# Expert stage start-up reworked: second index build split into parts, softmax-denominator product moved to another PSUM bank, Gelu table warm-up, last expert's weights taken later

A Trainium2 kernel in raw Bass, reviewed for correctness before it was run.

## The reference

~~~python
import numpy as np
import jax
import jax.numpy as jnp
def _softmax(x, axis=-1):
    return jax.nn.softmax(x, axis=axis)
def _gelu(x):
    return jax.nn.gelu(x, approximate=True)
def _silu(x):
    return jax.nn.silu(x)
def _sigmoid(x):
    return jax.nn.sigmoid(x)
def _layernorm(x, axis=-1, eps=1e-05):
    m = jnp.mean(x, axis=axis, keepdims=True)
    v = jnp.var(x, axis=axis, keepdims=True)
    return (x - m) / jnp.sqrt(v + eps)
def _scatter_add(tgt, idx, src, axis=0):
    return tgt.at[idx].add(src)
def _segment_sum(src, seg, n):
    return jax.ops.segment_sum(src, seg, n)
kernel_name = 'mk_audio_tower_d1_tok_audfeat512_r4_913191'
def setup_inputs(seed: int=0):
    np.random.seed(seed)
    _w = jnp.asarray
    def _rec_inputs():
        import jax
        import jax.numpy as jnp
        _rk = jax.random.key(seed)
        x = -0.000520686 + 1.00062 * jax.random.normal(jax.random.fold_in(_rk, 1), (16, 32, 750), jnp.float32)
        return x
    x = _rec_inputs()
    def _L0_tok_setup():
        import jax, jax.numpy as jnp
        import numpy as np
        ALPHA = 0.1
        def ewma(y, alpha=ALPHA):
            y_t = jnp.swapaxes(y, 0, 1)
            def step(carry, xt):
                c = alpha * xt + (1.0 - alpha) * carry
                return (c, c)
            _, out = jax.lax.scan(step, y_t[0], y_t[1:])
            out = jnp.concatenate([y_t[:1], out], axis=0)
            return jnp.swapaxes(out, 0, 1)
        key = jax.random.key(seed)
        k1, k2, k3, k4, k5 = jax.random.split(key, 5)
        B, C, T, D = (32, 32, 512, 128)
        x = jax.random.normal(k1, (B, C, T), dtype=jnp.float32)
        W_ve = jax.random.normal(k2, (D, C), dtype=jnp.float32) * (1.0 / np.sqrt(C))
        b_ve = jax.random.normal(k3, (D,), dtype=jnp.float32) * 0.01
        W_lin = jax.random.normal(k4, (D, D), dtype=jnp.float32) * (1.0 / np.sqrt(D))
        b_lin = jax.random.normal(k5, (D,), dtype=jnp.float32) * 0.01
        return {'x': x, 'W_ve': W_ve, 'b_ve': b_ve, 'W_lin': W_lin, 'b_lin': b_lin}
    _L0_tok_all = _L0_tok_setup()
    _L0_tok_in = {k: v for k, v in _L0_tok_all.items() if k in ('W_ve', 'b_ve', 'W_lin', 'b_lin')}
    del _L0_tok_all
    def _L0_attn_setup():
        import jax, jax.numpy as jnp
        import numpy as np
        import math
        HEADS = 8
        key = jax.random.key(seed)
        ks = jax.random.split(key, 9)
        B, T, E = (2, 512, 128)
        s = 1.0 / math.sqrt(E)
        return {'x': jax.random.normal(ks[0], (B, T, E), jnp.float32), 'wq': jax.random.normal(ks[1], (E, E), jnp.float32) * s, 'bq': jax.random.normal(ks[2], (E,), jnp.float32) * s, 'wk': jax.random.normal(ks[3], (E, E), jnp.float32) * s, 'bk': jax.random.normal(ks[4], (E,), jnp.float32) * s, 'wv': jax.random.normal(ks[5], (E, E), jnp.float32) * s, 'bv': jax.random.normal(ks[6], (E,), jnp.float32) * s, 'wg': jax.random.normal(ks[7], (E, E), jnp.float32) * s, 'bg': jax.random.normal(ks[8], (E,), jnp.float32) * s}
    _L0_attn_all = _L0_attn_setup()
    _L0_attn_in = {k: v for k, v in _L0_attn_all.items() if k in ('wq', 'bq', 'wk', 'bk', 'wv', 'bv', 'wg', 'bg')}
    del _L0_attn_all
    def _L0_ffn_setup():
        import jax, jax.numpy as jnp
        import numpy as np
        B, T, D = (4, 2048, 128)
        E, F, CAP = (8, 512, 1024)
        key = jax.random.key(seed)
        ks = jax.random.split(key, 6)
        s = 0.02
        return {'x': jax.random.normal(ks[0], (B, T, D), dtype=jnp.float32), 'Wr': jax.random.normal(ks[1], (D, E), dtype=jnp.float32) * s, 'W1': jax.random.normal(ks[2], (E, D, F), dtype=jnp.float32) * s, 'b1': jax.random.normal(ks[3], (E, F), dtype=jnp.float32) * s, 'W2': jax.random.normal(ks[4], (E, F, D), dtype=jnp.float32) * s, 'b2': jax.random.normal(ks[5], (E, D), dtype=jnp.float32) * s}
    _L0_ffn_all = _L0_ffn_setup()
    _L0_ffn_in = {k: v for k, v in _L0_ffn_all.items() if k in ('Wr', 'W1', 'b1', 'W2', 'b2')}
    del _L0_ffn_all
    return {'x': x, 'L0_tok_W_ve': _L0_tok_in['W_ve'], 'L0_tok_b_ve': _L0_tok_in['b_ve'], 'L0_tok_W_lin': _L0_tok_in['W_lin'], 'L0_tok_b_lin': _L0_tok_in['b_lin'], 'L0_attn_wq': _L0_attn_in['wq'], 'L0_attn_bq': _L0_attn_in['bq'], 'L0_attn_wk': _L0_attn_in['wk'], 'L0_attn_bk': _L0_attn_in['bk'], 'L0_attn_wv': _L0_attn_in['wv'], 'L0_attn_bv': _L0_attn_in['bv'], 'L0_attn_wg': _L0_attn_in['wg'], 'L0_attn_bg': _L0_attn_in['bg'], 'L0_ffn_Wr': _L0_ffn_in['Wr'], 'L0_ffn_W1': _L0_ffn_in['W1'], 'L0_ffn_b1': _L0_ffn_in['b1'], 'L0_ffn_W2': _L0_ffn_in['W2'], 'L0_ffn_b2': _L0_ffn_in['b2']}
def reference(x, L0_tok_W_ve, L0_tok_b_ve, L0_tok_W_lin, L0_tok_b_lin, L0_attn_wq, L0_attn_bq, L0_attn_wk, L0_attn_bk, L0_attn_wv, L0_attn_bv, L0_attn_wg, L0_attn_bg, L0_ffn_Wr, L0_ffn_W1, L0_ffn_b1, L0_ffn_W2, L0_ffn_b2):
    import jax
    import jax.numpy as jnp
    def _L0_tok_ref(x, W_ve, b_ve, W_lin, b_lin):
        import jax, jax.numpy as jnp
        import numpy as np
        ALPHA = 0.1
        def ewma(y, alpha=ALPHA):
            y_t = jnp.swapaxes(y, 0, 1)
            def step(carry, xt):
                c = alpha * xt + (1.0 - alpha) * carry
                return (c, c)
            _, out = jax.lax.scan(step, y_t[0], y_t[1:])
            out = jnp.concatenate([y_t[:1], out], axis=0)
            return jnp.swapaxes(out, 0, 1)
        xt = jnp.transpose(x, (0, 2, 1))
        B, T, C = xt.shape
        x_diff = jnp.concatenate([jnp.zeros((B, 1, C), dtype=xt.dtype), xt[:, 1:, :] - xt[:, :-1, :]], axis=1)
        x_emb = jnp.einsum('btc,dc->btd', x_diff, W_ve) + b_ve
        x_lr = ewma(x_emb)
        x_rl = jnp.flip(ewma(jnp.flip(x_emb, axis=1)), axis=1)
        x_smooth = (x_lr + x_rl) * 0.5
        return jnp.einsum('btd,ed->bte', x_smooth, W_lin) + b_lin
    def _L0_attn_ref(x, wq, bq, wk, bk, wv, bv, wg, bg):
        import jax, jax.numpy as jnp
        import numpy as np
        import math
        HEADS = 8
        B, T, E = x.shape
        H = HEADS
        D = E // H
        gammas = 1.0 - 2.0 ** (-5.0 - jnp.arange(H, dtype=jnp.float32))
        q = (x @ wq.T + bq).reshape(B, T, H, D)
        k = (x @ wk.T + bk).reshape(B, T, H, D)
        v = (x @ wv.T + bv).reshape(B, T, H, D)
        idx = jnp.arange(T)
        rel = idx[None, :] - idx[:, None]
        decay = jnp.where(rel[None] >= 0, gammas[:, None, None] ** rel[None].astype(jnp.float32), 0.0)
        scores = jnp.einsum('bihd,bjhd->bhij', q, k) / math.sqrt(D)
        scores = scores * decay[None]
        out = jnp.einsum('bhij,bjhd->bihd', scores, v).reshape(B, T, E)
        gate = jax.nn.silu(x @ wg.T + bg)
        return gate * out
    def _L0_ffn_ref(x, Wr, W1, b1, W2, b2):
        import jax, jax.numpy as jnp
        import numpy as np
        B, T, D = (4, 2048, 128)
        E, F, CAP = (8, 512, 1024)
        Bb, Tt, Dd = x.shape
        N = Bb * Tt
        C = min(CAP, N)
        x_flat = x.reshape(N, Dd)
        logits = x_flat @ Wr
        probs = jax.nn.softmax(logits, axis=0)
        vals, idx = jax.lax.top_k(probs.T, C)
        selected = x_flat[idx]
        h = jax.nn.gelu(jnp.einsum('ecd,edf->ecf', selected, W1) + b1[:, None, :], approximate=False)
        out_e = jnp.einsum('ecf,efd->ecd', h, W2) + b2[:, None, :]
        weighted = vals[..., None] * out_e
        output = jnp.zeros_like(x_flat).at[idx.reshape(-1)].add(weighted.reshape(-1, Dd))
        return output.reshape(Bb, Tt, Dd)
    h = _L0_tok_ref(x, L0_tok_W_ve, L0_tok_b_ve, L0_tok_W_lin, L0_tok_b_lin)
    h = h + _L0_attn_ref(_layernorm(h, axis=-1), L0_attn_wq, L0_attn_bq, L0_attn_wk, L0_attn_bk, L0_attn_wv, L0_attn_bv, L0_attn_wg, L0_attn_bg)
    h = h + _L0_ffn_ref(_layernorm(h, axis=-1), L0_ffn_Wr, L0_ffn_W1, L0_ffn_b1, L0_ffn_W2, L0_ffn_b2)
    return h
_drawn_inputs = setup_inputs
def setup_inputs(seed=0):
    import zlib
    import numpy as np
    out = dict(_drawn_inputs(seed))
    spreads = {}
    factors = {'L0_ffn_Wr': 64.0,
     'L0_ffn_W1': 64.0,
     'L0_ffn_b1': 200.0,
     'L0_ffn_W2': 64.0,
     'L0_ffn_b2': 200.0}
    for name, (base, spread) in spreads.items():
        noise = np.random.default_rng([zlib.crc32(name.encode()), seed]).standard_normal(out[name].shape)
        drawn = base * np.exp(spread * noise) if base else spread * noise
        out[name] = jnp.asarray(drawn.astype(out[name].dtype))
    for name, factor in factors.items():
        out[name] = (out[name] * factor).astype(out[name].dtype)
    return out
~~~

## The kernel before

This version passed the check below.

Parts that the change does not touch are left out, as marked.

~~~python
from contextlib import ExitStack
import numpy as np
import concourse.bass as bass
from concourse import mybir
F32 = mybir.dt.float32
BF16 = mybir.dt.bfloat16
I32 = mybir.dt.int32
U32 = mybir.dt.uint32
ALU = mybir.AluOpType
ACT = mybir.ActivationFunctionType
AX_X = mybir.AxisListType.X
B, CH, T, D = 16, 32, 750, 128
H, DH = 8, 16
C = 125
NC = T // C
HALF = NC // 2
N = B * T
E, F, CAP = 8, 512, 1024
FT = F // 128
G = CAP // 128
TILES = N // C
RUN = 4
RUNS = TILES // RUN
ROW = D + E + 2
MEAN_AT = D + E
RSTD_AT = D + E + 1
ALPHA = 0.1
EPS = 1e-5
ROUNDS = 16
DVE_PART = 500
HOT_PARTS = 3
BIG = 3e38
UNROLL = 4
class Item:
    def __init__(self, no, pair, slot):
        self.no, self.pair, self.slot = no, pair, slot
def item(no):
    return Item(no, no // 2, no % 2)
def early(it, n):
    return it is not None and isinstance(it.no, int) and it.no < n
BANKS = 4
ROW_BUFS = 3
SPLIT = 2 * D + 2 * DH
BLOCKS = 4
PER_BLOCK = B // BLOCKS
SMOOTH_AT = {PER_BLOCK * j - 6: j for j in range(2, BLOCKS)}
NORM_AT = {PER_BLOCK * j - 5: j for j in range(1, BLOCKS)}
VARIANCE_AT = {PER_BLOCK * j - 4: j for j in range(1, BLOCKS)}
POWER_AT = {PER_BLOCK * j - 3: j for j in range(1, BLOCKS)}
SPREAD_AT = {PER_BLOCK * j - 2: j for j in range(1, BLOCKS)}
# ... lines 51 to 75 left out
ORDER = unit_order()
AT = {u: k for k, u in enumerate(ORDER)}
UNITS = sorted({u for u, _ in ORDER if u[0] != "a"})
PAIRS = NC // 2
# ... lines 80 to 83 left out
CONSTS = {}
FIRST = D + CH + 1 + 1 + E + 128 + 128 + 1 + 4 + 128
def constants(lin_T=None, ve=None, lin_bias=None, router=None, projections=None):
# ... lines 87 to 92 left out
    parts = {
# ... lines 94 to 102 left out
        "projections": laid(projections, 4 * D),
        "ones": np.ones((128, 128)),
        "mask": ((p[:, None, None] >= i[None, None, :]) * gamma[None, ::DH, None] ** p[:, None, None]).reshape(128, H * C),
        "gate_decay": gamma[:, None] ** (-i[None, :]) / np.sqrt(DH),
# ... lines 107 to 119 left out
        "numbers": np.broadcast_to(np.concatenate([
            np.repeat(np.arange(128), RUN), np.repeat(np.arange(G), RUN),
            (np.arange(B)[None, :] * NC + np.arange(NC)[:, None]).reshape(-1)])[None, :],
            (128, (128 + G) * RUN + TILES)),
    }
    at = 0
# ... lines 126 to 131 left out
def program(nc, x, w1, b1, w2, b2, consts, bias_row, out):
    constants()
    rows_dram = nc.dram_tensor("rows_dram", (N, ROW), F32).ap()
# ... lines 135 to 138 left out
    with ExitStack() as ctx:
        def sb(name, shape, dt=F32):
            return ctx.enter_context(nc.sbuf_tensor(name, shape, dt))
        def psum(name, shape, dt=F32):
            return ctx.enter_context(nc.psum_tensor(name, shape, dt))
        def sem(name):
            return ctx.enter_context(nc.semaphore(name))
        cst = sb("cst", [128, consts.shape[1]])
        numbers16 = sb("numbers16", [128, (128 + G) * RUN + TILES], BF16)
        def const(name, rows=128):
            at, n = CONSTS[name]
# ... lines 150 to 154 left out
        def s1(name, shape, dt=F32):
            return stage1.enter_context(nc.sbuf_tensor(name, shape, dt))
# ... lines 157 to 195 left out
        def p1(name, shape):
            return stage1.enter_context(nc.psum_tensor(name, shape, F32))
# ... lines 198 to 662 left out
        def _(dve):
# ... lines 664 to 704 left out
            def first_roots():
                var = var_tok[:, :, :].rearrange("p c b -> p (c b)")
                dve.wait_ge(rooted, 1)
                dve.reciprocal(root_guess[:, :], root[:, :]).then_inc(root_stepped, 1)
                dve.wait_ge(root_stepped, 1)
                dve.scalar_tensor_tensor(root_step[:, 0, :], root_guess[:, :], -0.5, root_guess[:, :], ALU.mult,
# ... lines 711 to 831 left out
                    smooth_diff(j)
                if n in SPREAD_AT:
                    norm_rows(SPREAD_AT[n])
                if own is not None:
                    gated_out(own, 0)
                    low_scores(own, 2)
                if last is not None:
                    finish_rows(last)
                if j:
                    smooth_forward(j)
                if n in NORM_AT:
                    norm_products(NORM_AT[n])
                if own is not None:
                    gated_out(own, 1)
                if after is not None:
                    keys(after)
                    low_scores(after, 0)
                if j:
                    smooth_backward(j)
                if before is not None and not j:
                    norm_stats(before, 0)
                    norm_stats(before, 1)
                if own is not None:
                    gated_out(own, 2)
                if n in POWER_AT:
                    spread_rstd(POWER_AT[n])
            all_steps(step)
        stage1.close()
        def s2(name, shape, dt=F32):
            return ctx.enter_context(nc.sbuf_tensor(name, shape, dt))
        lg_rows = s2("lg_rows", [128, T])
        scratch = s2("scratch", [128, T])
        scratch_part = s2("scratch_part", [128, DVE_PART])
        scratch_act = s2("scratch_act", [128, T])
        scratch_act_part = s2("scratch_act_part", [128, T - DVE_PART])
        row_ends = s2("row_ends", [128, 2])
        ends = s2("ends", [1, 2, E])
        ends_all = s2("ends_all", [128, 2, E])
        ends_sel = s2("ends_sel", [128, 2, E])
        top_low = s2("top_low", [128, 2])
        neg_top = s2("neg_top", [128, 1 + E])
        exp_sum = s2("exp_sum", [128, 1])
        exp_sums = s2("exp_sums", [128, E])
        inv_sum = s2("inv_sum", [128, E])
        low = s2("low", [128, 1])
        width = [s2(f"width{k}", [128, 1]) for k in range(2)]
        thresholds = [s2(f"thresholds{k}", [128, 3]) for k in range(2)]
        not_left = s2("not_left", [128, 4])
        counts = s2("counts", [128, 2])
        sign_sums = s2("sign_sums", [128, 2])
        passed = s2("passed", [128, 3])
        n_passed = s2("n_passed", [128, 1])
        sure = s2("sure", [128, T])
        band = s2("band", [128, T])
        offsets = s2("offsets", [128, 2])
        sure_rank = s2("sure_rank", [128, T])
        band_rank = s2("band_rank", [128, T])
        place = s2("place", [128, T])
        place_tok = s2("place_tok", [C, E, TILES], I32)
        block_int = s2("block_int", [C, E, TILES], I32)
        slot_int = s2("slot_int", [C, E, TILES], I32)
        block16 = s2("block16", [C, E, TILES], BF16)
        slot16 = s2("slot16", [C, E, TILES], BF16)
        slot_hot = [s2(f"slot_hot{k}", [C, RUNS, 128, RUN], BF16) for k in range(2)]
        block_hot = s2("block_hot", [C, RUNS, G, RUN], BF16)
        block_val = [s2(f"block_val{k}", [C, RUNS, 2 * G, RUN], BF16) for k in range(2)]
        carrier = s2("carrier", [1, 1])
        idx_tile = s2("idx_tile", [128, G])
        idx = [s2(f"idx{k}", [128, G], U32) for k in range(2)]
        idx_add = [s2(f"idx_add{k}", [128, G], U32) for k in range(2)]
        taken = [s2(f"taken{k}", [128, G, ROW]) for k in range(2)]
        takenN = s2("takenN", [128, G, D])
        takenT = s2("takenT", [D, CAP])
        hidden = s2("hidden", [128, FT, CAP])
        weight_exp = s2("weight_exp", [128, G])
        weight = s2("weight", [128, G])
        y_sum = s2("y_sum", [128, G, D])
        y = [s2(f"y{k}", [128, G, D]) for k in range(2)]
        w1_sb = [s2(f"w1_sb{k}", [D, F]) for k in range(2)]
        w2_sb = [s2(f"w2_sb{k}", [128, FT, D]) for k in range(2)]
        b1_sb = [s2(f"b1_sb{k}", [128, FT]) for k in range(2)]
        b2_sb = [s2(f"b2_sb{k}", [128, D]) for k in range(2)]
        banks = [psum(f"bank2_{k}", [128, 512]) for k in range(8)]
        ps_idx, ps_T, ps_H, ps_slot, ps_Y = banks[0], banks[1:3], banks[3:5], banks[5], banks[6:8]
        turned = sem("turned")
        lg_copied = sem("lg_copied")
# ... lines 918 to 922 left out
        exp_done = sem("exp_done")
        exp_sums_done = sem("exp_sums_done")
        sums_spread = sem("sums_spread")
        inverse_done = sem("inverse_done")
        thresholds_set = sem("thresholds_set")
        counted_dve = sem("counted_dve")
# ... lines 929 to 938 left out
        hot_done = sem("hot_done")
        idx_ps = sem("idx_ps")
        idx_step = sem("idx_step")
        carried = sem("carried")
# ... lines 943 to 958 left out
        weights_in = [sem(f"weights_in{k}") for k in range(2)]
        def final(it, last):
            return last and it.slot == 1
        def parts(it, last):
            if final(it, last):
                return (0, 4, ps_Y[0]), (4, 6, ps_Y[1]), (6, 8, ps_T[0])
            return (0, 4, ps_Y[0]), (4, 8, ps_Y[1])
        def all_experts(eng, step):
            step(item(0), False)
            step(item(1), False)
            with eng.Fori(1, E // 2 - 1) as i:
                step(Item(i * 2, i, 0), False)
                step(Item(i * 2 + 1, i, 1), False)
            step(item(E - 2), True)
            step(item(E - 1), True)
        @block.sync
        def _(sp):
            def load(it):
                one = bass.ds(it.no, 1)
                got = weights_in[it.slot]
                if not early(it, 2):
                    sp.wait_ge(hidden_done, 8 * (it.no - 1))
                sp.dma_start(w1_sb[it.slot][:, :], w1[one].rearrange("a d f -> (a d) f")).then_inc(got, 16)
                sp.dma_start(b1_sb[it.slot][:, :], b1[one].rearrange("a (p t) -> (a p) t", t=FT)).then_inc(got, 16)
                if not early(it, 2):
                    sp.wait_ge(y_ps, 2 * (it.no - 1))
                sp.dma_start(w2_sb[it.slot][:, :, :], w2[one].rearrange("a (p t) d -> (a p) t d", t=FT)).then_inc(got, 16)
                if not early(it, 2):
                    sp.wait_ge(y_done, 2 * (it.no - 1))
                sp.dma_start(b2_sb[it.slot][:, :], b2[one].broadcast_to([128, D])).then_inc(got, 16)
            sp.wait_ge(logits_kept, B)
            load(item(0))
            load(item(1))
            with sp.Fori(1, E // 2) as i:
                load(Item(i * 2, i, 0))
                load(Item(i * 2 + 1, i, 1))
        @block.tensor
        def _(pe):
            def keep_warm(n, to, width=512):
                for k in range(n):
                    pe.matmul(to[:, 0:width], const("centre"), const("projections")[:, 0:width], start=True, stop=True)
            pe.wait_ge(logits_kept, B)
            for c in range(NC):
                m = pe.transpose(banks[c // HALF][:, chunk(c % HALF)], logits[:, c, :], ident[0:C, 0:C])
                if c % HALF == HALF - 1:
                    m.then_inc(turned, 1)
            keep_warm(2, banks[7])
            pe.wait_ge(dve_step, 2)
            for k in range(2):
                m = pe.transpose(banks[2][0:1, k * 128:(k + 1) * 128], row_ends[:, k:k + 1], ident)
            m.then_inc(ends_turned, 1)
            pe.wait_ge(ends_done, 2)
            pe.matmul(banks[3][:, 0:2 * E], const("ones")[0:1, :], ends[:, :, :].rearrange("p k e -> p (k e)"),
                      start=True, stop=True).then_inc(ends_spread, 1)
            keep_warm(1, banks[7])
            with pe.Fori(0, ROUNDS // UNROLL) as i:
                for j in range(UNROLL):
                    r = i * UNROLL + j
                    pe.wait_ge(thresholds_set, r + 1)
                    pe.matmul(banks[5][:, 0:3], const("same_expert"), const("sign_base"), start=True, stop=False,
                              skip_group_check=True)
                    keep_warm(5, banks[7], 128)
                    pe.wait_ge(counted_act, r + 1)
                    pe.matmul(banks[5][:, 1:3], const("same_expert"), sign_sums[:, :], start=False, stop=False,
                              skip_group_check=True)
                    pe.wait_ge(counted_dve, r + 1)
                    pe.matmul(banks[5][:, 0:2], const("same_twice"), counts[:, :], start=False, stop=True,
                              skip_group_check=True).then_inc(totals_done, 1)
                    keep_warm(2, banks[7], 128)
            keep_warm(6, banks[7])
            pe.wait_ge(rows_ranked, 1)
            pe.matmul(banks[4][:, 0:1], const("earlier_row"), sure_rank[:, T - 1:T], start=True, stop=True)
            pe.matmul(banks[4][:, 1:2], const("earlier_row"), band_rank[:, T - 1:T], start=True, stop=False,
                      skip_group_check=True)
            pe.matmul(banks[4][:, 1:2], const("same_expert"), sure_rank[:, T - 1:T], start=False, stop=True,
                      skip_group_check=True).then_inc(offsets_done, 1)
            keep_warm(3, banks[3])
            pe.wait_ge(place_done, 1)
            for c in range(NC):
                m = pe.transpose(banks[6 + c // 4][0:C, (c % 4) * 128:(c % 4 + 1) * 128], place[:, chunk(c)], ident)
                if c in (3, NC - 1):
                    m.then_inc(place_turned, 1)
            keep_warm(5, banks[3])
            def index(it):
                pe.wait_ge(idx_done, it.no)
                for t in range(TILES):
                    if t % (TILES // HOT_PARTS) == 0:
                        if early(it, 1) and t:
                            keep_warm(1, banks[3])
                        pe.wait_ge(hot_done, it.no * HOT_PARTS + t // (TILES // HOT_PARTS) + 1)
                    m = pe.matmul(ps_idx[:, 0:2 * G], slot_hot[it.slot][:, t // RUN, :, t % RUN],
                                  block_val[it.slot][:, t // RUN, :, t % RUN],
                                  start=(t == 0), stop=(t == TILES - 1))
                m.then_inc(idx_ps, 1)
            index(item(0))
            keep_warm(4, banks[3])
            pe.wait_ge(exp_sums_done, 1)
            pe.matmul(banks[4][:, 0:E], const("ones"), exp_sums[:, :], start=True, stop=True).then_inc(sums_spread, 1)
            keep_warm(8, banks[3])
            pe.wait_ge(inverse_done, 1)
            def step(it, last):
                def turn(k):
                    pe.wait_ge(taken_normed, it.no * 2 + k + 1)
                    pe.wait_ge(takenT_done, it.no * 2)
                    for g in range(4):
                        m = pe.transpose(ps_T[k][:, g * 128:(g + 1) * 128], takenN[:, 4 * k + g, :], ident)
                    m.then_inc(taken_turned, 1)
                turn(0)
                if not final(it, last):
                    index(Item(it.no + 1, it.pair + it.slot, 1 - it.slot))
                pe.wait_ge(weights_in[it.slot], it.pair * 64 + 64)
                def first_layer(k):
                    pe.wait_ge(takenT_done, it.no * 2 + k + 1)
                    for f in range(FT):
                        u = k * FT + f
                        pe.wait_ge(hidden_done, it.no * 8 + max(u - 1, 0))
                        pe.matmul(ps_H[u % 2][:, :], w1_sb[it.slot][:, f * 128:(f + 1) * 128],
                                  takenT[:, k * 512:(k + 1) * 512], start=True, stop=True).then_inc(hidden_ps, 1)
                def second_layer(lo, hi, ps):
                    pe.wait_ge(hidden_done, it.no * 8 + 4 + lo // 4 * 4)
                    pe.wait_ge(y_done, it.no * 2)
                    for g in range(lo, hi):
                        for f in range(FT):
                            m = pe.matmul(ps[:, (g - lo) * D:(g - lo + 1) * D], hidden[:, f, g * 128:(g + 1) * 128],
                                          w2_sb[it.slot][:, f, :], start=(f == 0), stop=(f == FT - 1),
                                          skip_group_check=True)
                    m.then_inc(y_ps, 1)
                first, *rest = parts(it, last)
                if not early(it, 1):
                    turn(1)
                first_layer(0)
                if early(it, 1):
                    turn(1)
                second_layer(*first)
                first_layer(1)
                for part in rest:
                    second_layer(*part)
            all_experts(pe, step)
        @block.scalar
        def _(act):
            with act.Fori(0, ROUNDS // UNROLL) as i:
                for j in range(UNROLL):
                    r = i * UNROLL + j
                    act.wait_ge(thresholds_set, r + 1)
                    act.activation(scratch_act[:, :], lg_rows[:, :], ACT.Sign, bias=thresholds[j % 2][:, 2:3], scale=-1.0,
                                   accum_out=sign_sums[:, 1:2])
                    act.activation(scratch_act_part[:, :], lg_rows[:, DVE_PART:T], ACT.Sign, bias=thresholds[j % 2][:, 1:2],
                                   scale=-1.0, accum_out=sign_sums[:, 0:1]).then_inc(counted_act, 1)
            act.wait_ge(top_done, 1)
            act.wait_ge(counted_act, ROUNDS)
            act.activation(scratch_act[:, :], lg_rows[:, :], ACT.Exp, bias=neg_top[:, 0:1],
                           accum_out=exp_sum[:, :]).then_inc(exp_done, 1)
            def normalise(it, k):
                act.wait_ge(taken_in[it.slot][k], it.pair * 64 + 64)
                act.wait_ge(taken_turned, it.no * 2)
                for g in range(4 * k, 4 * k + 4):
                    i = act.activation(takenN[:, g, :], taken[it.slot][:, g, 0:D], ACT.Identity,
                                       bias=taken[it.slot][:, g, MEAN_AT:MEAN_AT + 1],
                                       scale=taken[it.slot][:, g, RSTD_AT:RSTD_AT + 1])
                i.then_inc(taken_normed, 1)
            def weights_of(it, groups=slice(0, G)):
                for half in range(groups.start // 4, groups.stop // 4):
                    act.wait_ge(taken_in[it.slot][half], it.pair * 64 + 64)
                act.wait_ge(weight_done, it.no)
                act.activation(weight_exp[:, groups],
                               taken[it.slot][:, groups, bass.ds(it.no + D, 1)].rearrange("p g a -> p (g a)"),
                               ACT.Exp, bias=neg_top[:, bass.ds(it.no + 1, 1)]
                               ).then_inc(half_weights if groups.stop < G else weight_step, 1)
            def step(it, last):
                def copy_turned(k):
                    act.wait_ge(taken_turned, it.no * 2 + k + 1)
                    act.wait_ge(hidden_ps, it.no * 8)
                    act.copy(takenT[:, k * 512:(k + 1) * 512], ps_T[k][:, :]).then_inc(takenT_done, 1)
                def gelus(k):
                    for f in range(FT):
                        u = k * FT + f
                        act.wait_ge(hidden_ps, it.no * 8 + u + 1)
                        act.activation(hidden[:, f, k * 512:(k + 1) * 512], ps_H[u % 2][:, :], ACT.Gelu,
                                       bias=b1_sb[it.slot][:, f:f + 1]).then_inc(hidden_done, 1)
                if early(it, 1):
                    normalise(it, 0)
                copy_turned(0)
                if early(it, 1):
                    weights_of(it, slice(0, 4))
                act.wait_ge(weights_in[it.slot], it.pair * 64 + 64)
                act.wait_ge(y_ps, it.no * 2)
                if not early(it, 1):
                    copy_turned(1)
                gelus(0)
                if early(it, 1):
                    normalise(it, 1)
                    copy_turned(1)
                gelus(1)
                if early(it, 1):
                    weights_of(it, slice(4, G))
                if not final(it, last):
                    after = Item(it.no + 1, it.pair + it.slot, 1 - it.slot)
                    normalise(after, 0)
                    normalise(after, 1)
                    weights_of(after)
            all_experts(act, step)
        @block.gpsimd
        def _(pool):
            last_token = pool.to_reg(N - 1)
            def carry_waits(count):
                pool.wait_ge(carried, count)
                pool.tensor_tensor(carrier[:, :], const("ones")[0:1, 0:1], const("ones")[0:1, 0:1],
                                   ALU.mult).then_inc(carried, 1)
            def take(it):
                pool.wait_ge(idx_done, it.no + 1)
                if not early(it, 2):
                    pool.wait_ge(taken_normed, it.no * 2 - 2)
                    pool.wait_ge(weight_step, it.no - 1)
                carry_waits(0 if early(it, 1) else it.no * 3 - 2)
                for g in range(G):
                    pool.indirect_dma_start(
                        out=taken[it.slot][:, g, :], out_offset=None, in_=rows_dram[:, :],
                        in_offset=bass.IndirectOffsetOnAxis(ap=idx[it.slot][:, g:g + 1], axis=0),
                        bounds_check=last_token, oob_is_err=False).then_inc(taken_in[it.slot][g // 4], 16)
            for k in range(ROW_BUFS):
                pool.wait_ge(rows_out[k], 16 * len(range(k, B, ROW_BUFS)))
                pool.wait_ge(h2_out[k], 16 * len(range(k, B, ROW_BUFS)))
            take(item(0))
            def step(it, last):
                if not final(it, last):
                    after = Item(it.no + 1, it.pair + it.slot, 1 - it.slot)
                    take(after)
                for k, (lo, hi, _) in enumerate(parts(it, last)):
                    pool.wait_ge(y_done, it.no * 2 + k + 1)
                    if k == 0:
                        pool.wait_ge(added[1 - it.slot], (it.pair + it.slot) * 128)
                    carry_waits(it.no * 3 + k + (1 if final(it, last) else 2))
                    for g in range(lo, hi):
                        pool.indirect_dma_start(
                            out=out_rows[:, :], out_offset=bass.IndirectOffsetOnAxis(ap=idx_add[it.slot][:, g:g + 1], axis=0),
                            in_=y[it.slot][:, g, :], in_offset=None, bounds_check=last_token, oob_is_err=True,
                            compute_op=ALU.add).then_inc(added[it.slot], 16)
            all_experts(pool, step)
            for k in range(2):
                pool.wait_ge(added[k], E // 2 * 128)
        @block.vector
        def _(dve):
            dve.tensor_copy(numbers16[:, :], const("numbers"))
            for k in range(2):
                dve.wait_ge(turned, k + 1)
                dve.tensor_copy(lg_rows[:, k * HALF * C:(k + 1) * HALF * C], banks[k][:, 0:HALF * C]
                                ).then_inc(lg_copied, 1)
            dve.wait_ge(lg_copied, 2)
# ... lines 1207 to 1209 left out
            for k, op in enumerate((ALU.max, ALU.min)):
                dve.tensor_reduce(ends[:, k, :], banks[2][0:1, k * 128:(k + 1) * 128].rearrange("p (b e) -> p e b", e=E),
                                  AX_X, op).then_inc(ends_done, 1)
            dve.wait_ge(ends_spread, 1)
            dve.tensor_copy(ends_all[:, :, :].rearrange("p k e -> p (k e)"), banks[3][:, 0:2 * E]).then_inc(dve_step, 1)
            dve.wait_ge(dve_step, 3)
            dve.tensor_tensor(ends_sel[:, :, :], ends_all[:, :, :],
                              const("expert_of").unsqueeze(1).broadcast_to([128, 2, E]), ALU.mult).then_inc(dve_step, 1)
            dve.tensor_scalar(neg_top[:, 1:1 + E], ends_all[:, 0, :], -1.0, None, ALU.mult)
            dve.wait_ge(dve_step, 4)
            dve.tensor_reduce(top_low[:, :], ends_sel[:, :, :], AX_X, ALU.add).then_inc(dve_step, 1)
            dve.wait_ge(dve_step, 5)
            dve.tensor_scalar(neg_top[:, 0:1], top_low[:, 0:1], -1.0, None, ALU.mult).then_inc(top_done, 1)
            dve.tensor_tensor(width[1][:, :], top_low[:, 0:1], top_low[:, 1:2], ALU.subtract).then_inc(dve_step, 1)
            dve.tensor_copy(low[:, :], top_low[:, 1:2])
# ... lines 1225 to 1239 left out
            with dve.Fori(0, ROUNDS // UNROLL) as i:
                for j in range(UNROLL):
# ... lines 1242 to 1250 left out
                    dve.wait_ge(totals_done, r + 1)
                    dve.tensor_scalar(passed[:, :], banks[5][:, 0:3], float(2 * (N - CAP)), None, ALU.is_le, ALU.add,
                                      accum_out=n_passed[:, :]).then_inc(round_step, 1)
                    dve.wait_ge(round_step, r * 4 + 3)
# ... lines 1255 to 1262 left out
            dve.scalar_tensor_tensor(band[:, :], lg_rows[:, :], low[:, 0:1], sure[:, :], ALU.is_ge,
                                     ALU.subtract).then_inc(dve_step, 1)
            ones = const("ones")[:, 0:1].broadcast_to([128, T])
            dve.tensor_tensor_scan(sure_rank[:, :], ones, sure[:, :], 0.0, ALU.mult, ALU.add)
            dve.wait_ge(dve_step, 10)
            dve.tensor_tensor_scan(band_rank[:, :], ones, band[:, :], 0.0, ALU.mult, ALU.add).then_inc(rows_ranked, 1)
            dve.wait_ge(offsets_done, 1)
            dve.tensor_copy(offsets[:, :], banks[4][:, 0:2]).then_inc(dve_step, 1)
            dve.wait_ge(dve_step, 11)
            dve.scalar_tensor_tensor(sure_rank[:, :], sure_rank[:, :], offsets[:, 0:1], sure[:, :], ALU.add, ALU.mult)
# ... lines 1273 to 1277 left out
            def split_places(lo, hi, step):
                for k, (first, last) in enumerate(((0, 4), (4, NC))):
                    dve.wait_ge(place_turned, k + 1)
                    dve.tensor_copy(place_tok[:, lo:hi, first * B:last * B],
                                    banks[6 + k][0:C, 0:(last - first) * 128].rearrange("p (t e) -> p e t", e=E)[:, lo:hi, :]
                                    ).then_inc(split_step, 1)
                mine = slice(lo, hi)
# ... lines 1285 to 1295 left out
            at += G * RUN
            tile_nos = numbers16[0:C, at:at + TILES].rearrange("p (u t) -> p u t", t=RUN).unsqueeze(2)
            def hot(it, ks=range(HOT_PARTS)):
                mine = bass.ds(it.no, 1)
                if early(it, 2):
                    slots = slot16[:, mine, :].rearrange("p a (u t) -> p (a u) t", t=RUN).unsqueeze(2)
                else:
                    own = ps_slot[0:C, it.slot * TILES:(it.slot + 1) * TILES]
                    slots = own.rearrange("p (u t) -> p u t", t=RUN).unsqueeze(2)
                blocks = block16[:, mine, :].rearrange("p a (u t) -> p (a u) t", t=RUN).unsqueeze(2)
                if 0 in ks:
                    dve.wait_ge(hot_done, it.no * HOT_PARTS)
                    if not early(it, 2):
                        dve.tensor_copy(own, slot16[:, mine, :].rearrange("p a t -> p (a t)")).then_inc(slots_kept, 1)
                    dve.tensor_tensor(block_hot[:, :, :, :], block_nos.broadcast_to([C, RUNS, G, RUN]),
                                      blocks.broadcast_to([C, RUNS, G, RUN]), ALU.is_equal).then_inc(hot_step, 1)
                    if not early(it, 2):
                        dve.wait_ge(idx_ps, it.no - 1)
                    dve.wait_ge(hot_step, it.no + 1)
                    dve.tensor_scalar(block_val[it.slot][:, :, 0:G, :], block_hot[:, :, :, :], const("partition", C), None,
                                      ALU.mult)
                    dve.tensor_tensor(block_val[it.slot][:, :, G:2 * G, :], block_hot[:, :, :, :],
                                      tile_nos.broadcast_to([C, RUNS, G, RUN]), ALU.mult)
                n = RUNS // HOT_PARTS
                if not early(it, 2):
                    dve.wait_ge(slots_kept, it.no - 1)
                for k in ks:
                    runs = slice(k * n, (k + 1) * n)
                    dve.tensor_tensor(slot_hot[it.slot][:, runs, :, :], slot_nos.broadcast_to([C, n, 128, RUN]),
                                      slots[:, runs].broadcast_to([C, n, 128, RUN]), ALU.is_equal).then_inc(hot_done, 1)
            def list_out(it):
                dve.wait_ge(idx_ps, it.no + 1)
                dve.tensor_scalar(idx_tile[:, :], ps_idx[:, G:2 * G], float(C), None, ALU.mult).then_inc(idx_step, 1)
                if not early(it, 2):
                    for half in range(2):
                        dve.wait_ge(taken_in[it.slot][half], it.pair * 64)
                    dve.wait_ge(idx_kept, it.no - 1)
                dve.wait_ge(idx_step, it.no + 1)
                dve.tensor_tensor(idx[it.slot][:, :], idx_tile[:, :], ps_idx[:, 0:G], ALU.add).then_inc(idx_done, 1)
            split_places(0, 1, 0)
            hot(item(0))
            list_out(item(0))
            split_places(1, E, 4)
            dve.wait_ge(exp_done, 1)
            dve.tensor_scalar(exp_sums[:, :], const("expert_of"), exp_sum[:, 0:1], None, ALU.mult).then_inc(exp_sums_done, 1)
            dve.wait_ge(sums_spread, 1)
            dve.reciprocal(inv_sum[:, :], banks[4][:, 0:E]).then_inc(inverse_done, 1)
            hot(item(1))
            def step(it, last):
                if not final(it, last):
                    after = Item(it.no + 1, it.pair + it.slot, 1 - it.slot)
                    list_out(after)
                if not last:
                    hot(Item(it.no + 2, it.pair + 1, it.slot), (0,))
                def weights(groups):
                    return dve.tensor_scalar(weight[:, groups], weight_exp[:, groups], inv_sum[:, bass.ds(it.no, 1)], None,
                                             ALU.mult)
                dve.wait_ge(y_done, it.no * 2)
                if early(it, 1):
                    dve.wait_ge(half_weights, 1)
                    weights(slice(0, 4)).then_inc(half_scaled, 1)
                else:
                    dve.wait_ge(weight_step, it.no + 1)
                    weights(slice(0, G)).then_inc(weight_done, 1)
                if not early(it, 2):
                    dve.wait_ge(added[it.slot], it.pair * 128)
                dve.wait_ge(idx_done, it.no + 1)
                dve.tensor_copy(idx_add[it.slot][:, :], idx[it.slot][:, :]).then_inc(idx_kept, 1)
                for k, (lo, hi, ps) in enumerate(parts(it, last)):
                    if early(it, 1) and k:
                        dve.wait_ge(weight_step, 1)
                        weights(slice(4, G)).then_inc(weight_done, 1)
                    dve.wait_ge(y_ps, it.no * 2 + k + 1)
                    dve.tensor_tensor(y_sum[:, lo:hi, :], ps[:, 0:(hi - lo) * D].rearrange("p (g d) -> p g d", d=D),
                                      b2_sb[it.slot][:, :].unsqueeze(1).broadcast_to([128, hi - lo, D]), ALU.add
                                      ).then_inc(y_step, 1)
                    dve.wait_ge(y_step, it.no * 2 + k + 1)
                    if early(it, 1) and k == 0:
                        dve.wait_ge(half_scaled, 1)
                    else:
                        dve.wait_ge(weight_done, it.no + 1)
                    dve.tensor_tensor(y[it.slot][:, lo:hi, :], y_sum[:, lo:hi, :],
                                      weight[:, lo:hi].unsqueeze(2).broadcast_to([128, hi - lo, D]), ALU.mult
                                      ).then_inc(y_done, 1)
                    if not last:
                        hot(Item(it.no + 2, it.pair + 1, it.slot), (k + 1,))
            all_experts(dve, step)
_INS = ["x", "L0_ffn_W1", "L0_ffn_b1", "L0_ffn_W2", "L0_ffn_b2"]
def kernel(**inputs):
    import concourse.bacc as bacc
    from concourse.bass_utils import run_bass_kernel_spmd
    nc = bacc.Bacc("TRN2", target_bir_lowering=False, num_devices=1)
    data = {name: np.ascontiguousarray(inputs[name]) for name in _INS}
    data["L0_ffn_W1"] = np.ascontiguousarray(
        data["L0_ffn_W1"].reshape(E, D, 128, FT).transpose(0, 1, 3, 2).reshape(E, D, F))
# ... lines 1391 to 1397 left out
    for name, a in data.items():
        arrays[f"in_{name}"] = a
        args.append(nc.dram_tensor(f"in_{name}", a.shape, mybir.dt.from_np(a.dtype), kind="ExternalInput").ap())
    args.append(nc.dram_tensor("out", (B, T, D), F32, kind="ExternalOutput").ap())
# ... lines 1402 to 1405 left out
~~~

## The change

The change shortens the start of the expert stage. The second expert's index matmuls begin as soon as each third of its one-hot matrix is ready. The softmax denominator is computed inside step 0 in `banks[5]`, so the tensor engine need not wait for the reciprocal before the first expert. A one-column Gelu on `neg_top` loads the activation table ahead of the first real Gelu. The last expert's exponential weights move between its two Gelu halves, and the clock-warming matmuls are resized to 128 columns.

~~~diff
--- before.py
+++ after.py
@@ -870,8 +870,9 @@
         ends_sel = s2("ends_sel", [128, 2, E])
         top_low = s2("top_low", [128, 2])
         neg_top = s2("neg_top", [128, 1 + E])
         exp_sum = s2("exp_sum", [128, 1])
+        gelu_table = s2("gelu_table", [128, 1])
         exp_sums = s2("exp_sums", [128, E])
         inv_sum = s2("inv_sum", [128, E])
         low = s2("low", [128, 1])
         width = [s2(f"width{k}", [128, 1]) for k in range(2)]
@@ -1038,34 +1039,41 @@
                 m = pe.transpose(banks[6 + c // 4][0:C, (c % 4) * 128:(c % 4 + 1) * 128], place[:, chunk(c)], ident)
                 if c in (3, NC - 1):
                     m.then_inc(place_turned, 1)
             keep_warm(5, banks[3])
-            def index(it):
+            def index(it, ks=range(HOT_PARTS)):
+                n = TILES // HOT_PARTS
                 pe.wait_ge(idx_done, it.no)
-                for t in range(TILES):
+                for t in range(ks.start * n, ks.stop * n):
                     if t % (TILES // HOT_PARTS) == 0:
                         if early(it, 1) and t:
-                            keep_warm(1, banks[3])
+                            keep_warm(2, banks[3], 128)
                         pe.wait_ge(hot_done, it.no * HOT_PARTS + t // (TILES // HOT_PARTS) + 1)
                     m = pe.matmul(ps_idx[:, 0:2 * G], slot_hot[it.slot][:, t // RUN, :, t % RUN],
                                   block_val[it.slot][:, t // RUN, :, t % RUN],
                                   start=(t == 0), stop=(t == TILES - 1))
-                m.then_inc(idx_ps, 1)
+                if ks.stop == HOT_PARTS:
+                    m.then_inc(idx_ps, 1)
             index(item(0))
-            keep_warm(4, banks[3])
-            pe.wait_ge(exp_sums_done, 1)
-            pe.matmul(banks[4][:, 0:E], const("ones"), exp_sums[:, :], start=True, stop=True).then_inc(sums_spread, 1)
-            keep_warm(8, banks[3])
-            pe.wait_ge(inverse_done, 1)
+            keep_warm(14, banks[3], 128)
+            index(item(1), range(0, 1))
+            keep_warm(4, banks[3], 128)
+            index(item(1), range(1, 2))
+            keep_warm(1, banks[3], 128)
             def step(it, last):
                 def turn(k):
                     pe.wait_ge(taken_normed, it.no * 2 + k + 1)
                     pe.wait_ge(takenT_done, it.no * 2)
                     for g in range(4):
                         m = pe.transpose(ps_T[k][:, g * 128:(g + 1) * 128], takenN[:, 4 * k + g, :], ident)
                     m.then_inc(taken_turned, 1)
                 turn(0)
-                if not final(it, last):
+                if early(it, 1):
+                    index(item(1), range(2, HOT_PARTS))
+                    pe.wait_ge(exp_sums_done, 1)
+                    pe.matmul(banks[5][:, 0:E], const("ones"), exp_sums[:, :], start=True, stop=True
+                              ).then_inc(sums_spread, 1)
+                elif not final(it, last):
                     index(Item(it.no + 1, it.pair + it.slot, 1 - it.slot))
                 pe.wait_ge(weights_in[it.slot], it.pair * 64 + 64)
                 def first_layer(k):
                     pe.wait_ge(takenT_done, it.no * 2 + k + 1)
@@ -1139,24 +1147,28 @@
                     normalise(it, 0)
                 copy_turned(0)
                 if early(it, 1):
                     weights_of(it, slice(0, 4))
+                    act.activation(gelu_table[:, :], neg_top[:, 0:1], ACT.Gelu)
                 act.wait_ge(weights_in[it.slot], it.pair * 64 + 64)
                 act.wait_ge(y_ps, it.no * 2)
                 if not early(it, 1):
                     copy_turned(1)
                 gelus(0)
                 if early(it, 1):
                     normalise(it, 1)
                     copy_turned(1)
+                if final(it, last):
+                    weights_of(it)
                 gelus(1)
                 if early(it, 1):
                     weights_of(it, slice(4, G))
                 if not final(it, last):
                     after = Item(it.no + 1, it.pair + it.slot, 1 - it.slot)
                     normalise(after, 0)
                     normalise(after, 1)
-                    weights_of(after)
+                    if not last:
+                        weights_of(after)
             all_experts(act, step)
         @block.gpsimd
         def _(pool):
             last_token = pool.to_reg(N - 1)
@@ -1337,15 +1349,16 @@
             list_out(item(0))
             split_places(1, E, 4)
             dve.wait_ge(exp_done, 1)
             dve.tensor_scalar(exp_sums[:, :], const("expert_of"), exp_sum[:, 0:1], None, ALU.mult).then_inc(exp_sums_done, 1)
-            dve.wait_ge(sums_spread, 1)
-            dve.reciprocal(inv_sum[:, :], banks[4][:, 0:E]).then_inc(inverse_done, 1)
             hot(item(1))
             def step(it, last):
                 if not final(it, last):
                     after = Item(it.no + 1, it.pair + it.slot, 1 - it.slot)
                     list_out(after)
+                if early(it, 1):
+                    dve.wait_ge(sums_spread, 1)
+                    dve.reciprocal(inv_sum[:, :], banks[5][:, 0:E]).then_inc(inverse_done, 1)
                 if not last:
                     hot(Item(it.no + 2, it.pair + 1, it.slot), (0,))
                 def weights(groups):
                     return dve.tensor_scalar(weight[:, groups], weight_exp[:, groups], inv_sum[:, bass.ds(it.no, 1)], None,
~~~

## The check

The check is the build for the chip, then a run in the instruction-level simulator with its race detector on. The run must end, and the outputs must be finite and agree with the reference within bounds. The ways it can end:

A. it passes
B. a data race: two accesses to the same memory (SBUF, PSUM or DRAM) that nothing orders, a PSUM bank conflict among them
C. a semaphore race: a wait that different increments can meet, or an increment or clear that is not ordered with a wait and can change what the wait sees
D. deadlock or hang: instructions wait on each other for ever, whether the build finds the cycle, the simulator stops, or the run times out
E. NaN or inf turns up in an output or on the way
F. wrong values: finite, but they differ from the reference by more than the check allows
G. a read of memory that was never written or still holds another tile's data, or an access out of bounds
H. the build refuses the kernel: no space, an operand or instruction that the hardware rules do not allow, or a check of the builder such as low-precision accumulation
I. the chip stops the program with an error

## The review, before the run

**Index split.** `n` = 96 // 3 = 32. For item 1 the three calls wait for `hot_done` >= 4, 5 and 6, which `hot(item(1))` supplies. `start` is set only at t = 0 and `stop` only at t = 95. `idx_ps` rises once, to 2, which `list_out(item(1))` awaits. `pe.wait_ge(idx_done, it.no)` means item 0's list has been read out of `ps_idx` before the overwrite. The matmuls and transposes in between go to banks 3 and 1, so the open group in bank 0 keeps its bits. Safe.

**Deadlock.** DVE runs `hot(item(1))` without `sums_spread`, so the tensor engine gets counts 4 to 6. It then issues the sums product before `weights_in`, and DVE waits for `sums_spread` only after `list_out(item(1))`. No cycle.

**Dropped `pe.wait_ge(inverse_done, 1)`.** It protected bank 4, which is `ps_H[1]`. The sums no longer use that bank, and its earlier offsets were read before `place_done`. Banks 6 and 7, read by `split_places`, are covered because `hot_done` >= 4 comes after those reads. Safe.

**Dropped DVE `sums_spread` wait before `hot(item(1))`.** It also ordered the `block16` and `slot16` writes before their reads. `hot(item(0))` reads `block16` directly after `split_places(0, 1, 0)`, and its `hot_done` wait is for zero. The unshown tail of `split_places` must therefore already wait for its own writes. Safe by inference.

**`inv_sum` read by `weights`.** Nothing waits for `inverse_done` any more. `hot(item 2, (0,))` waits for `hot_step` >= 3, raised by a DVE instruction later than the reciprocal. The kernel already lets a later increment cover earlier work, as with `block_val` under `hot_done`. Ordered.

**Bank 5, the least trusted place.** `ps_slot` is `banks[5]`. Three of the accesses there in step 0 matter here:
- The tensor engine writes columns 0:8, and DVE waits for `sums_spread`. This pair is ordered.
- `dve.reciprocal(inv_sum[:, :], banks[5][:, 0:E])` reads columns 0:8 on 128 partitions.
- `hot(Item(2, 1, 0), (0,))` runs `dve.tensor_copy(own, ...)`, with `own = ps_slot[0:C, 0:96]`. It overwrites columns 0:8 on 125 partitions.

The only wait between the last two is `dve.wait_ge(hot_done, 6)`. Count 6 was raised by `hot(item(1))`, before the reciprocal was issued, so it proves nothing about the reciprocal. The `slots_kept` and `hot_step` waits come after the copy. The write after read rests on DVE program order alone.

Elsewhere the kernel does not rely on that. `idx_kept` exists only to order DVE's read of `idx` before DVE's rewrite. `wait_ge(y_done, it.no * 2)` guards `weight` in the same way. `carried`, `counted_act` at `ROUNDS` and the separate scratch tiles avoid same-engine overwrites. Real values would probably be right, since the read leads the write in one pipeline. A detector that requires completion order would report the pair.

**Last expert's weights.** Steps 0 to 5 make the weights of items 1 to 6, step 6 skips, and step 7 makes item 7. `weight_step` reaches 8, which DVE awaits. `weights_of(7)` needs `weight_done` >= 7, from DVE step 6. `taken_in[1]` reaches 256. `gelus(0)` of step 7 needs nothing from DVE step 7. Safe.

**Gelu warm-up.** `neg_top` is ordered by `top_done`. `gelu_table` is written once and never read, and its input is finite. It adds four bytes per partition before padding, so space is not a concern.

**Builder checks.** **Group check.** The sums product starts a fresh group in a bank whose earlier groups used `skip_group_check`. Small risk.

**Numerics.** The same products and reciprocal are computed, so values should not move.

Chances: A 0.35, B 0.57, C 0.01, D 0.02, E 0.005, F 0.015, G 0.01, H 0.015, I 0.005.

Forecast: B

## The result

The version failed with a data race.

~~~text
RaceCondition: Single-core race (core 0)
WRITE(bank2_5) without proper synchronization with prior op READ(bank2_5) which is DVE instruction #646, but this WRITE is only synchronized with DVE instructions through #644.
Prior Instruction I-7265 : DVE Reciprocal wait:S[sums_spread]>=1 out=[dt.float32@inv_sum_set:[[8, 128], [1, 8]]] in=[dt.float32@bank2_5_set:[[512, 128], [1, 8]]]  update:S[inverse_done]++1
Current Instruction I-7267 : DVE TensorCopy wait:S[hot_done]>=6 out=[dt.float32@bank2_5_set:[[512, 125], [1, 96]]] in=[dt.bfloat16@slot16_set+192:[[768, 125], [1, 96]]]  update:S[slots_kept]++1
  F
~~~

## The repair

A later version passed the same check. Against the failing version:

~~~diff
--- before.py
+++ after.py
@@ -1352,18 +1352,19 @@
             dve.tensor_scalar(exp_sums[:, :], const("expert_of"), exp_sum[:, 0:1], None, ALU.mult).then_inc(exp_sums_done, 1)
             hot(item(1))
             def step(it, last):
                 if not final(it, last):
                     after = Item(it.no + 1, it.pair + it.slot, 1 - it.slot)
                     list_out(after)
                 if early(it, 1):
                     dve.wait_ge(sums_spread, 1)
                     dve.reciprocal(inv_sum[:, :], banks[5][:, 0:E]).then_inc(inverse_done, 1)
+                    dve.wait_ge(inverse_done, 1)
                 if not last:
                     hot(Item(it.no + 2, it.pair + 1, it.slot), (0,))
                 def weights(groups):
                     return dve.tensor_scalar(weight[:, groups], weight_exp[:, groups], inv_sum[:, bass.ds(it.no, 1)], None,
                                              ALU.mult)
                 dve.wait_ge(y_done, it.no * 2)
                 if early(it, 1):
                     dve.wait_ge(half_weights, 1)
                     weights(slice(0, 4)).then_inc(half_scaled, 1)
~~~

## Why

**The fault.** The change moved the softmax denominator from `banks[4]` to `banks[5]`, and `banks[5]` is also `ps_slot`, which the vector engine itself writes. In step 0 the vector engine now issues, in this order:

1. `list_out(item(1))`, which ends with the write of `idx` and its `idx_done` increment.
2. `dve.reciprocal(inv_sum[:, :], banks[5][:, 0:E]).then_inc(inverse_done, 1)`, which reads columns 0:8 on 128 partitions.
3. `hot(Item(2, 1, 0), (0,))`. Item 2 is not `early(it, 2)`, so the first engine instruction is `dve.tensor_copy(own, ...)`. With slot 0, `own` is `ps_slot[0:C, 0:96]`, that is columns 0:96 on 125 partitions.

The copy overwrites all eight columns that the reciprocal reads, on 125 of its 128 partitions. The only wait between the two is `dve.wait_ge(hot_done, it.no * HOT_PARTS)`, which is 2 × 3 = 6. Items 0 and 1 each raise `hot_done` three times, so 6 is reached by `hot(item(1))`, before the reciprocal is issued. The `slots_kept` and `hot_step` waits follow the copy.

**The message.** Both printed instructions match: a Reciprocal on `sums_spread` >= 1 reading `[[512, 128], [1, 8]]`, and a TensorCopy on `hot_done` >= 6 writing `[[512, 125], [1, 96]]`. The read is DVE #646 and the write is ordered only through #644.

If the numbers count engine instructions one by one, #645 is the `idx` addition and #644 the `idx_tile` product. `list_out` waits for the latter with `dve.wait_ge(idx_step, it.no + 1)`. That would be the latest DVE completion the engine had waited for.

**Why the earlier version was clean.** There the reciprocal read `banks[4]`. The next writer of that bank in the code shown is the tensor engine through `ps_H[1]`, held back by `pe.wait_ge(inverse_done, 1)`. The change removed that wait, correctly for bank 4. But the next writer of the new bank is the vector engine, and it received no wait in exchange. `inverse_done` was still raised, with no waiter left in the lines shown.

**The repair.** Its single new line, `dve.wait_ge(inverse_done, 1)`, stands between the reciprocal and the `hot` call. The copy cannot be issued until the reciprocal has completed its read. This is a cure, not a silencing: it adds the missing order between the two accesses.

It cannot deadlock, since the increment comes from the instruction just before it on the same engine. It sits under `if early(it, 1)`, so it is paid once. The rest of the change stayed as it was and passed: the split `index` calls, the Gelu warm-up, the moved `weights_of`, and the denominator in `banks[5]`.

**What is not settled.** The message of the first run names one race. The new wait also orders `inv_sum` before `weights` reads it, so the passing run does not show whether the `hot_step` wait alone would have covered that pair. The tool's word "through" suggests it would. Putting the sums in columns of bank 5 that no `own` slice uses, from 192 up, might also have served (not run); the message does not say whether the detector compares columns or whole banks.

## On a chip

Nothing shown measures this case, a write after a read on one engine; the copy follows an eight-column read through the same in-order queue, so harm seems unlikely but is not excluded. The Trainium skill, page "VectorE: DVE Perf Modes", says that the drain between vector instructions is no data-visibility fence and reports stale reads for the opposite order, a read after a write. If the copy did overtake, the affected elements of `inv_sum` would hold reciprocals of values copied from `slot16`, and the expert weights would be wrong without an error.

## The review in hindsight

The review named the fault and chose the right letter. The deciding step was: "Count 6 was raised by `hot(item(1))`, before the reciprocal was issued, so it proves nothing about the reciprocal." It came from resolving `ps_slot` to `banks[5]`, laying out the accesses to that bank in step 0 and asking which increment met the one wait in between.

Comparing with `idx_kept` and the `y_done` guard on `weight` was also sound: it showed that this kernel orders same-engine overwrites by semaphore, which turned a doubtful case into a likely report.

One sentence is weaker than it reads. "Real values would probably be right, since the read leads the write in one pipeline" rests on no measurement shown. It did not alter the forecast.

## What to carry to other kernels

When a value moves to another PSUM bank, list every alias of the new bank and find the next writer after the last read. The wait that protected the old bank guarded against the old bank's next writer, and it may have to move to another engine. A semaphore that is still incremented but has lost its last waiter deserves a look. Same-engine program order on the vector engine is not enough for the race detector: a count raised before the read was issued does not order the write that follows it.
